# A change to a kernel

A Trainium2 kernel in raw Bass. Each change is traced through the code before it is run; then its result is given, and at the end why.

## The inputs

The reference program's inputs, by name, type and shape:

~~~text
x: float32 [8, 256, 128]
ctx_768: float32 [8, 256, 96]
L0_xattn_W_Q: float32 [128, 128]
L0_xattn_W_K: float32 [96, 128]
L0_xattn_W_V: float32 [96, 128]
L0_xattn_W_O: float32 [128, 128]
L0_xattn_ln_lat_g: float32 [128]
L0_xattn_ln_lat_b: float32 [128]
L0_xattn_ln_in_g: float32 [96]
L0_xattn_ln_in_b: float32 [96]
L0_ffn_W_r: float32 [128, 128]
L0_ffn_W_k: float32 [128, 128]
L0_ffn_W_v: float32 [128, 128]
L0_ffn_mu_r: float32 [128]
L0_ffn_mu_k: float32 [128]
L1_xattn_Wq: float32 [128, 128]
L1_xattn_bq: float32 [128]
L1_xattn_Wk: float32 [96, 128]
L1_xattn_bk: float32 [128]
L1_xattn_Wv: float32 [96, 128]
L1_xattn_bv: float32 [128]
L1_xattn_W1: float32 [128, 256]
L1_xattn_b1: float32 [256]
L1_xattn_W2: float32 [256, 128]
L1_xattn_b2: float32 [128]
L1_ffn_router_w: float32 [8, 128]
L1_ffn_w_gate: float32 [8, 256, 128]
L1_ffn_w_up: float32 [8, 256, 128]
L1_ffn_w_down: float32 [8, 128, 256]
L2_xattn_Wq: float32 [128, 128]
L2_xattn_bq: float32 [128]
L2_xattn_Wk: float32 [96, 128]
L2_xattn_bk: float32 [128]
L2_xattn_Wv: float32 [96, 128]
L2_xattn_bv: float32 [128]
L2_xattn_Wo: float32 [128, 128]
L2_xattn_bo: float32 [128]
L2_ffn_ln_g: float32 [128]
L2_ffn_ln_b: float32 [128]
L2_ffn_rW: float32 [128, 8]
L2_ffn_rb: float32 [8]
L2_ffn_W1: float32 [8, 128, 256]
L2_ffn_b1: float32 [8, 256]
L2_ffn_W2: float32 [8, 256, 128]
L2_ffn_b2: float32 [8, 128]
L3_xattn_ln1_g: float32 [128]
L3_xattn_ln1_b: float32 [128]
L3_xattn_ln2_g: float32 [96]
L3_xattn_ln2_b: float32 [96]
L3_xattn_Wq: float32 [128, 128]
L3_xattn_bq: float32 [128]
L3_xattn_Wk: float32 [96, 128]
L3_xattn_bk: float32 [128]
L3_xattn_Wv: float32 [96, 128]
L3_xattn_bv: float32 [128]
L3_xattn_Wo: float32 [128, 128]
L3_xattn_bo: float32 [128]
L3_ffn_gate_w: float32 [8, 128]
L3_ffn_w1: float32 [8, 128, 128]
L3_ffn_w2: float32 [8, 128, 128]
L3_ffn_w3: float32 [8, 128, 128]
L3_ffn_w1s: float32 [1, 128, 128]
L3_ffn_w2s: float32 [1, 128, 128]
L3_ffn_w3s: float32 [1, 128, 128]
~~~

## The kernel

This version passes the check below. Parts that the changes do not touch are left out, as marked.

~~~python
from contextlib import ExitStack
import math
import concourse.bass as bass
from concourse import mybir
import numpy as np
F32 = mybir.dt.float32
BF16 = mybir.dt.bfloat16
I32 = mybir.dt.int32
ALU = mybir.AluOpType
ACT = mybir.ActivationFunctionType
AX = mybir.AxisListType.X
P = 128
B = 8
T = 256
D = 128
C = 96
NT = B * T // P
# ... lines 18 to 20 left out
BT = BLK // P
# ... lines 22 to 30 left out
PACKS = {
    "consts": [("ident", 128), ("index", 8), ("upper", 128), ("iota", 128), ("earlier", 64), ("fulls", 8)],
    "att0": [("wq", 128), ("wk", 128), ("wv", 128), ("xg", 1), ("xb", 1), ("cg", 1), ("cb", 1), ("wo", 128)],
    "ffn0": [("wr", 128), ("wk", 128), ("wv", 128), ("mur", 1), ("muk", 1)],
    "att1": [("wq", 128), ("wk", 128), ("wv", 128), ("bq", 1), ("bk", 1), ("bv", 256),
             ("w1", 256), ("b1", 2), ("w2", 256), ("bo", 128)],
    "moe1": [("router", 8), ("experts", 6144)],
    "att2": [("wq", 128), ("wk", 128), ("wv", 128), ("bq", 1), ("bk", 1), ("bv", 128), ("wo", 128), ("bo", 128),
             ("later", 128)],
    "moe2": [("router", 8), ("rb", 8), ("xg", 1), ("xb", 1), ("experts", 4096)],
    "att3": [("wq", 128), ("wk", 128), ("wv", 128), ("bq", 1), ("bk", 1), ("bv", 128), ("wo", 128), ("bo", 128),
             ("xg", 1), ("xb", 1), ("cg", 1), ("cb", 1)],
    "moe3": [("router", 8), ("w1", 9 * 128), ("w3", 9 * 128), ("w2", 9 * 128)],
}
STAGES = [s for s in PACKS if s != "consts"]
ATT = ("att0", "att1", "att2")
FLOWS = {"att0": ("att0", "att1"), "att2": ("att2",)}
EARLY = ("att2", 0)
EARLY_BEATS = [(), (), (), (0, 1), (2, 3), (4, 5), (6,), (7,)]
MOE = ("moe1", "moe2", "moe3")
SORTED = ("moe1", "moe2")
EXPERT = {"moe1": 768, "moe2": 512}
PARTS = 2
FIRST_PART = 4
PART = (range(0, 2 * FIRST_PART), range(2 * FIRST_PART, NT))
NORMED = {"moe1": (range(0, 8), range(8, 14), range(14, NT)), "moe2": (range(0, 6), range(6, 8), range(8, 14), range(14, NT))}
CHUNKS = {"moe1": ((0, 1, 2, 3), (4, 5, 6, 7), (8, 9, 10, 11), (12, 13), (14, 15)),
          "moe2": ((0, 1, 2, 3), (4, 5), (6, 7), (8, 9, 10, 11), (12, 13), (14, 15))}
TURN_BANKS = {"moe1": (4, 4, 0, 1, 5), "moe2": (4, 4, 4, 0, 1, 5), "att3": (6, 0, 0, 0), "moe3": (0, 1, 0, 6)}
def part_tiles(g):
    return E + (2 * P * len(PART[g]) - E) // P
PART_AT = (0, part_tiles(0))
TILES = (part_tiles(0), part_tiles(1))
ALL_TILES = sum(TILES)
AHEAD = 6
KEPT = 4
BACK = 16
SORT_STEPS = {
    "moe1": {"stats": ((-1, 3), (2, 3)), "rstd": ((-1, 4), (2, 4)), "norm": ((-1, 8), (2, 6)),
# ... lines 70 to 79 stand in the diff
ZEROINGS = len(ZERO_STEPS) + 1
SORT_BEATS = {"logits": -1, "top": -2, "exp": -1, "first": -1, "second": 0, "mark": 0, "rank": 0, "weigh": 1,
              "place": 2, "load": 3}
EARLY_TILES = (33, 34, 36, 37, 39, 41, 43, 45)
JOIN_TILES = {"moe1": (30, 32, 33, 34, 36, 38, 40, 42), "moe2": (29, 31, 33, 35, 37, 39, 41, 43)}
PLUS_TILES = range(5, 5 + NT)
JOIN_STEPS = {0: (8,), 1: (9, 10, 11), 2: (12,), 3: (13, 14, 15)}
LAST_TILES = {"stats": 36, "norm": 39, "turn": 40}
FETCHED_EARLY = 4
IN_FLIGHT = 3
REGISTERS = 3
SEND_TILE = 4
FETCH_TILE = 25
ROW_BEATS = {8: [1, 2, 3, 4, 4, 5, 5, 6], 16: [1 + u for u in range(16)]}
MAX_CHAIN = {8: (0, 2, 2), 16: (0, 3, 3)}
RING = 8
GROUP = 4
STRIP = P // GROUP
REGIONS = 2
COL_BEAT = {8: 3, 16: 6}
GROUP_LAG = 5
VALUE_BEAT = 4
NORM_BEAT = {8: 4, 16: 7}
PLACE_BEAT = {8: 5, 16: 7}
MIX_BEATS = {"stats": (5, 5), "rstd": (6, 6), "norm": (7, 10), "turn": (3, 5), "turned": (4, 6), "rk": (6, 10), "gate": (7, 11),
             "gated": (5, 6), "mixed": (6, 7)}
CHAIN = ("turn", "finish", "turn_o", "ot", "proj", "hid", "proj2", "residual")
CHAIN_BEATS = {8: (1, 2, 4, 5, 6, None, None, 7), 16: (1, 2, 4, 5, 6, 7, 9, 10)}
H = HEADS
PER_BATCH = {s: (1, 8) for s in ATT}
PER_MIX = {"ffn0": (1, 8)}
ALL_ATT = {s: (1, 8) for s in (*ATT, "att3")}
AT_ONCE = ("moe1", "moe2", "att3", "moe3")
GROUPS = {"moe1": PART, "moe2": PART, "att3": tuple(range(t, t + BT) for t in range(0, NT, BT)),
          "moe3": (range(0, NT - BT), range(NT - BT, NT))}
ROUTE_STEPS = {"moe1": 41, "moe2": 42, "moe3": 17}
NORM_GROUPS = {s: (len(NORMED[s] if s in SORTED else GROUPS[s]), 1) for s in AT_ONCE}
CHUNKED = {s: (len(CHUNKS[s]), 1) for s in SORTED}
PER_TILE = {s: (ALL_TILES, 1) for s in SORTED}
EVENTS = {
# ... lines 120 to 124 left out
    "zt_psum": {**PER_BATCH, **{s: (4, 1) for s in AT_ONCE}, **CHUNKED, "att3": (8, 1)},
    "zt_ready": {**PER_BATCH, **{s: (4, 1) for s in AT_ONCE}, **CHUNKED, "att3": (8, 1)},
    "x_plus": {"moe2": (2 + NT, 1)},
# ... lines 128 to 130 left out
    "v_psum": ALL_ATT,
# ... lines 132 to 219 left out
def build(nc, args, out):
    counts = Counts()
    done = counts.done
    with ExitStack() as ctx:
        def sb(name, shape, dt=F32):
            return ctx.enter_context(nc.sbuf_tensor(name, shape, dt))
        sem = {name: ctx.enter_context(nc.semaphore(name)) for name in EVENTS}
# ... lines 227 to 246 left out
        ctx_sb = sb("ctx_sb", [P, NT, C])
        ctxt_sb = sb("ctxt_sb", [C, B * T])
# ... lines 249 to 253 left out
        def par(stage, name, rows=P):
            at = 0
            for n, w in PACKS[stage]:
                if n == name:
                    return pack[stage][0:rows, at:at + w]
                at += w
            raise KeyError(name)
# ... lines 261 to 265 left out
        stats = sb("stats", [P, NT, 6])
        moments = sb("moments", [P, NT, 2])
        var_eps = sb("var_eps", [P, 2, NT])
        rstd = sb("rstd", [P, 2, NT])
# ... lines 270 to 272 left out
        ct = sb("ct", [C, 2, T])
# ... lines 274 to 312 left out
        place = sb("place", [P, 2, len(PART[0])])
# ... lines 314 to 319 left out
        turned = ht[:, 1, 1, :].rearrange("p (n c) -> p n c", n=2)
# ... lines 321 to 344 left out
        ps = ctx.enter_context(nc.psum_tensor("ps", [P, 8, 512], F32))
# ... lines 346 to 353 left out
        def max_chain(link):
            return lambda s: [row_beats(s)[-1] + MAX_CHAIN[H[s]]["split turn copy".split().index(link)]]
# ... lines 356 to 406 left out
        def logits_at(s, tiles):
            if s in SORTED:
                first = GROUPS[s][0 if tiles[0] in GROUPS[s][0] else 1][0]
                bank = TURN if s == "moe2" and first == 0 else SIDE
                return ps[:, bank, (tiles[0] - first) * E:(tiles[-1] + 1 - first) * E]
            bank = SIDE if tiles[0] in GROUPS[s][1] else 1 if s == "moe3" else 5
# ... lines 413 to 417 left out
        def last_chunk(s, g):
            return [i for i, chunk in enumerate(chunks_of(s)) if chunk[-1] <= GROUPS[s][g][-1]][-1]
# ... lines 420 to 423 left out
        def context_event(i):
            return 2 * i + 1
# ... lines 426 to 434 left out
        def wait(eng, name, stage, b, k=None):
            value = done(name, stage, b, k)
            if isinstance(value, int) and value <= 0:
                return
            eng.wait_ge(sem[name], value)
# ... lines 440 to 453 left out
        def ranks_at(s, g):
            n = len(GROUPS[s][g])
            bank, at = ((TURN if s == "moe2" else SIDE, P), (5, 0))[g]
# ... lines 457 to 496 left out
        def _(sp):
# ... lines 498 to 510 left out
            def load_tile(s, j):
                g, (i, landed) = part_of(j), ring(s, j, AHEAD)
                if j == PART_AT[g]:
                    for k in range(IN_FLIGHT):
                        sp.wait_ge(sent[k], sends_of(s, GROUPS[s][g][-1] + 1, k))
# ... lines 516 to 546 left out
            for flow in FLOWS:
                if flow == "att2":
                    pass_tiles("moe1")
                for g, heads, (s, p), (sm, m), (sa, a), (sd, d), (sn, n) in steps_of(flow):
# ... lines 551 to 569 left out
                    if (s, p) == EARLY:
                        wait(sp, "y_psum", "moe1", 0)
                        sp.dma_start(pack["moe2"][:, 0:cols["moe2"]], args["moe2"]).then_inc(loaded["moe2"], 16)
# ... lines 573 to 581 left out
            pass_tiles("moe2")
            wait(sp, "y_psum", "moe2", 0)
            sp.dma_start(pack["moe3"][:, 0:cols["moe3"]], args["moe3"]).then_inc(loaded["moe3"], 16)
            def spread(first, last):
                at = slice(first * BLK, (last + 1) * BLK)
# ... lines 587 to 610 left out
        def _(dve):
# ... lines 612 to 619 left out
            def take_stats(s, n, context):
# ... lines 621 to 628 left out
                for t in range(2):
                    last = dve.bn_stats(stats[:, t, :], x_sb[:, 2 * n + t, :])
                if context:
                    for t in range(2):
                        last = dve.bn_stats(stats[:, 2 + t, :], ctx_sb[:, 2 * n + t, :])
                last.then_inc(sem["stats_taken"], 1)
                wait(dve, "stats_taken", s, n)
                for t in range(4 if context else 2):
                    last = dve.bn_aggr(moments[:, t, :], stats[:, t, :])
                last.then_inc(sem["moments_ready"], 1)
            def apply_norm(s, n, context):
                wait(dve, "rstd_ready", s, n)
                wait(dve, "moments_ready", s, n)
                wait(dve, "zt_psum", s, n - 1)
                for t in range(2):
                    last = dve.tensor_scalar(z[:, t, :], x_sb[:, 2 * n + t, :], moments[:, t, 0:1], rstd[:, 0, t:t + 1],
                                             ALU.subtract, ALU.mult)
                if context:
                    for t in range(2):
                        cn = ctx_sb[:, 2 * n + t, :]
                        last = dve.tensor_scalar(cn, cn, moments[:, 2 + t, 0:1], rstd[:, 0, 2 + t:3 + t],
                                                 ALU.subtract, ALU.mult)
                last.then_inc(sem["z_ready"], 1)
            def stats_all(s, g, tiles):
# ... lines 653 to 659 left out
                for t in tiles:
                    last = dve.bn_stats(stats[:, t, :], x_sb[:, t, :])
                last.then_inc(sem["stats_taken"], 1)
                moments_all(s, g, tiles)
            def moments_all(s, g, tiles):
                wait(dve, "stats_taken", s, 0, g)
                for t in tiles:
                    last = dve.bn_aggr(moments[:, t, :], stats[:, t, :])
                last.then_inc(sem["moments_ready"], 1)
            def apply_all(s, g, tiles):
                wait(dve, "moments_ready", s, 0, g)
                wait(dve, "rstd_ready", s, 0, g)
                wait(dve, "zt_psum", before(s), 99)
                for t in tiles:
                    last = dve.tensor_scalar(z[:, t, :], x_sb[:, t, :], moments[:, t, 0:1], rstd[:, 0, t:t + 1],
                                             ALU.subtract, ALU.mult)
                    if t in [chunk[-1] for chunk in chunks_of(s)]:
                        last.then_inc(sem["z_ready"], 1)
            def keep_of_norm(s):
                r1 = rstd[:, 1, :]
# ... lines 680 to 695 left out
            def residual(s, d):
                bias = s != "att0"
                wait(dve, "proj_psum", s, d)
                if bias:
                    wait(dve, "xb_ready", s, d)
                base = xb[:, :, :] if bias else x_sb[:, 2 * d:2 * d + 2, :]
# ... lines 702 to 704 left out
            def place_values(s, p):
                nh, dh = H[s], D // H[s]
                wait(dve, "v_psum", s, p)
# ... lines 708 to 724 left out
            def beat(flow, step, u):
# ... lines 726 to 730 left out
                if u == mix_at("stats", heads) and f is not None:
# ... lines 732 to 748 left out
                if f is not None and u == mix_at("norm", heads):
# ... lines 750 to 762 left out
                if nxt in SORTED:
                    for i, tiles in enumerate(NORMED[nxt][:-1]):
                        if (tail, u) == SORT_STEPS[nxt]["stats"][i]:
                            stats_all(nxt, i, tiles)
                        if (tail, u) == SORT_STEPS[nxt]["norm"][i]:
                            apply_all(nxt, i, tiles)
                    if sort_at(nxt, "top", tail, u):
                        route_logits(nxt, 0)
                    if sort_at(nxt, "first", tail, u):
                        route_pick(nxt, 0, (0,))
                    if sort_at(nxt, "second", tail, u):
                        route_pick(nxt, 0, (1,))
                    if sort_at(nxt, "mark", tail, u):
                        mark_picks(nxt, 0)
                    if sort_at(nxt, "place", tail, u):
                        for part in range(2):
                            place_tokens(nxt, 0, part)
                    if sort_at(nxt, "weigh", tail, u):
# ... lines 781 to 785 left out
            def attention(flow):
                first = FLOWS[flow][0]
                nxt = after(FLOWS[flow][-1])
                dve.wait_ge(loaded[first], 16)
                if (first, 0) != EARLY:
                    take_stats(first, 0, first == "att0")
                    apply_norm(first, 0, first == "att0")
# ... lines 793 to 827 left out
                wait(dve, "mix_scaled", "ffn0", 0, 0)
                for n in ("wk", "wr"):
                    last = dve.tensor_tensor(mix_w[n][:, 0, :], par("ffn0", n), mix_w[n][:, 1, :], ALU.subtract)
                last.then_inc(sem["mix_scaled"], 1)
            def single_head():
                s = "att3"
                dve.wait_ge(loaded[s], 16)
                for step in range(B + 2):
                    p, m, d = step, step - 1, step - 2
                    if step == 0:
                        apply_all(s, 1, GROUPS[s][1])
                    if valid(m):
                        wait(dve, "s_psum", s, m)
                        dve.tensor_reduce(negmax[:, :, 0:1].rearrange("p t h -> p (t h)"),
                                          ps[:, 2, :].rearrange("p (t k) -> p t k", t=2), AX, ALU.max, negate=True)\
                            .then_inc(sem["smax_ready"], 1)
                    if step >= 3 and 2 * (step - 3) in GROUPS["moe3"][0]:
                        wait(dve, "x_updated", s, step - 3)
                        for t in range(2 * (step - 3), 2 * (step - 3) + 2):
                            last = dve.bn_stats(stats[:, t, :], x_sb[:, t, :])
                        if step == B:
                            last.then_inc(sem["stats_taken"], 1)
                    if step == B:
                        moments_all("moe3", 0, GROUPS["moe3"][0])
                    if valid(p):
                        wait(dve, "v_psum", s, p)
                        wait(dve, "pv_psum", s, p - 3)
                        bv = par(s, "bv").unsqueeze(1).to_broadcast([P, 2, D])
                        dve.tensor_tensor(v2[:, p % 3, :, :], ps[:, 1, 0:2 * D].rearrange("p (t c) -> p t c", t=2), bv,
                                          ALU.add).then_inc(sem["v_ready"], 1)
                    if valid(d):
                        wait(dve, "rden_ready", s, d)
                        wait(dve, "pv_psum", s, d)
                        wait(dve, "ot_psum", s, d - 1)
                        for t in range(2):
                            last = dve.tensor_scalar(o[:, t, :], ps[:, 4, t * D:(t + 1) * D], rden3[:, d % 2, t:t + 1], None,
                                                     ALU.mult)
                        last.then_inc(sem["o_ready"], 1)
# ... lines 866 to 871 stand in the diff
                        dve.tensor_tensor(x_sb[:, 2 * d:2 * d + 2, :], ps[:, 6, 0:2 * D].rearrange("p (t c) -> p t c", t=2),
                                          xb[:, :, :], ALU.add).then_inc(sem["x_updated"], 1)
# ... lines 874 to 881 stand in the diff
                        apply_all("moe3", 0, GROUPS["moe3"][0])
                    if step == B + 1:
                        route_logits("moe3", 0)
            steps_taken = {}
            def router_of(s, g):
                ts = slice(GROUPS[s][g][0], GROUPS[s][g][-1] + 1)
                n = len(GROUPS[s][g])
                def chain(ins):
                    k = steps_taken.get(s, 0)
                    ins.then_inc(sem["route_steps"], 1)
                    wait(dve, "route_steps", s, 0, k)
                    steps_taken[s] = k + 1
                def over(a):
                    return a.unsqueeze(2).to_broadcast([P, n, E])
                return (chain, over, index8.unsqueeze(1).to_broadcast([P, n, E]), lg[:, ts, :],
                        [r[:, ts, :] for r in rt], [r[:, ts] for r in rs], weights[:, ts, :])
            def route_logits(s, g):
                chain, over, idx, lgg, rtg, rsg, wg = router_of(s, g)
                lp = logits_at(s, GROUPS[s][g]).rearrange("p (n e) -> p n e", e=E)
                wait(dve, "logits_psum", s, 0, g)
                if s == "moe2":
                    rb = par(s, "rb").unsqueeze(1).to_broadcast([P, len(GROUPS[s][g]), E])
                    chain(dve.tensor_tensor(lgg, lp, rb, ALU.add))
                else:
                    chain(dve.tensor_copy(lgg, lp))
                chain(dve.tensor_reduce(rsg[0], lgg, AX, ALU.max))
                dve.tensor_tensor(rtg[0], lgg, over(rsg[0]), ALU.subtract).then_inc(sem["route_exp_in"], 1)
            def route_pick(s, g, rounds=(0, 1), piece=None):
                chain, over, idx, e_all, rtg, rsg, wg = router_of(s, g)
                for r in rounds:
                    src = e_all if r == 0 else rtg[0]
                    if piece != 1:
                        if r == 0:
                            wait(dve, "route_exp", s, 0, g)
                            chain(dve.tensor_reduce(rsg[0], e_all, AX, ALU.add))
                            chain(dve.reciprocal(rsg[3], rsg[0]))
                        chain(dve.tensor_reduce(rsg[1], src, AX, ALU.max))
                        chain(dve.tensor_tensor(rtg[1], src, over(rsg[1]), ALU.is_equal))
# ... lines 920 to 926 left out
            def route_weights(s, g):
# ... lines 928 to 932 left out
                else:
                    chain(dve.tensor_tensor(rtg[2], rtg[2], over(rsg[3]), ALU.mult))
                    chain(dve.tensor_reduce(rsg[0], rtg[2], AX, ALU.add))
                    if s == "moe2":
# ... lines 937 to 942 left out
            def mark_picks(s, g):
# ... lines 944 to 946 left out
                n = len(GROUPS[s][g])
# ... lines 948 to 950 left out
            def place_tokens(s, g, part):
                chain, over, idx, e_all, rtg, rsg, wg = router_of(s, g)
                tiles, at = GROUPS[s][g], lists_of(s)
# ... lines 954 to 970 left out
                if part == 1:
# ... lines 972 to 974 left out
                    chain(dve.tensor_reduce(place[:, :, 0:n], each, AX, ALU.add))
                    dve.tensor_copy(placed[:, :, ts], place[:, :, 0:n]).then_inc(sem["placed_ready"], 1)
# ... lines 977 to 986 left out
            def join_outputs(s, t):
                if s == "moe2":
# ... lines 989 to 997 left out
            def beside_tile(s, j):
                at = SORT_BEATS
                if j == at["top"]:
                    route_logits(s, 1)
                if j == at["first"]:
                    route_pick(s, 1, (0,))
                if j == at["second"]:
                    route_pick(s, 1, (1,))
                if j == at["mark"]:
                    mark_picks(s, 1)
                if j == at["weigh"]:
                    route_weights(s, 1)
                if j == at["place"]:
                    place_tokens(s, 1, 0)
                    place_tokens(s, 1, 1)
                if j == at["load"]:
                    place_tokens(s, 1, 2)
            def beside_later_tile(s, j):
                if s == "moe2" and j == PLUS_TILES[0]:
                    keep_of_norm(s)
                if s == "moe2" and j in PLUS_TILES:
# ... lines 1019 to 1021 left out
                if s == "moe2":
                    if j == LAST_TILES["stats"]:
                        dve.wait_ge(loaded["att3"], 16)
                        stats_all("att3", 0, GROUPS["att3"][0])
                    if j == LAST_TILES["norm"]:
                        apply_all("att3", 0, GROUPS["att3"][0])
                elif j in EARLY_TILES:
                    beside_last_tiles(EARLY_TILES.index(j))
            def beside_last_tiles(e):
                first = EARLY[0]
                if e == 0:
                    dve.wait_ge(loaded[first], 16)
                    take_stats(first, 0, False)
                if e == 1:
                    apply_norm(first, 0, False)
                for u in EARLY_BEATS[e]:
                    beat(first, next(steps_of(first)), u)
            def sorted_tiles(s):
                for j in range(-2, ALL_TILES + 1):
                    beside_tile(s, j)
                    if s == "moe2" and 0 <= j < ALL_TILES:
                        dve.wait_ge(sem["ht_psum"], done("ht_psum", s, 0, j))
                        dve.wait_ge(sem["y_psum"], done("y_psum", s, 0, j - 2)) if j >= 2 else None
                        dve.tensor_copy(turned[:, j % 2, :], ps[:, 3, 0:T]).then_inc(sem["ht_ready"], 1)
# ... lines 1046 to 1070 left out
            def experts(s):
                dve.wait_ge(loaded[s], 16)
                if s in SORTED:
                    stats_all(s, len(NORMED[s]) - 1, NORMED[s][-1])
                    apply_all(s, len(NORMED[s]) - 1, NORMED[s][-1])
                    sorted_tiles(s)
                    if s == "moe2":
                        stats_all("att3", 1, GROUPS["att3"][1])
# ... lines 1079 to 1081 left out
                stats_all(s, 1, GROUPS[s][1])
                apply_all(s, 1, GROUPS[s][1])
# ... lines 1084 to 1113 left out
        def _(pool):
            pool.wait_ge(const_ready, 1)
            def make_rstd_all(s, g, tiles):
                wait(pool, "moments_ready", s, 0, g)
                wait(pool, "z_ready", before(s), 99)
                wait(pool, "x_plus", "moe2", 99) if s == "att3" else None
                ts = slice(tiles[0], tiles[-1] + 1)
                a, b = (1.0 + EPS, EPS * EPS) if s in ("moe2", "att3") else (1.0, EPS)
                last = pool.tensor_scalar(var_eps[:, 0, ts], moments[:, ts, 1], a, b, ALU.mult, ALU.add)
                rows = 1
                if s == "moe2":
# ... lines 1125 to 1128 left out
                pool.tensor_tensor(rstd[:, 0:rows, ts], var_eps[:, 0:rows, ts], neghalf[:, 0:rows, ts], ALU.pow)\
                    .then_inc(sem["rstd_ready"], 1)
            def make_rstd(s, n, context):
# ... lines 1132 to 1141 left out
                pool.tensor_tensor(rstd[:, 0, 0:c], var_eps[:, 0, 0:c], neghalf[:, 0, 0:c], ALU.pow)\
# ... lines 1143 to 1175 left out
            def attention(flow):
                first = FLOWS[flow][0]
                nxt = after(FLOWS[flow][-1])
                make_rstd(first, 0, first == "att0") if (first, 0) != EARLY else None
                pad_values() if first == "att0" else None
                total = B * len(FLOWS[flow])
                for tail, heads, (s, p), (sm, m), (sa, a), (sd, d), (sn, n) in steps_of(flow):
# ... lines 1183 to 1185 left out
                    for u in range(heads):
                        if u == 0 and valid(n):
                            make_rstd(sn, n, sn == "att0")
                        if u == mix_at("rstd", heads) and f is not None:
# ... lines 1190 to 1208 left out
                        for i in range(len(NORMED[nxt]) - 1) if nxt in SORTED else ():
                            if (tail, u) == SORT_STEPS[nxt]["rstd"][i]:
                                make_rstd_all(nxt, i, NORMED[nxt][i])
                        n, odd = divmod(H[s] * tail + u - SEND_FROM[nxt], SEND_EVERY[nxt]) if nxt in SORTED else (0, 1)
                        if nxt in SORTED and not odd and 0 <= n < 2 * len(GROUPS[nxt][0]):
# ... lines 1214 to 1232 left out
            def send_row(s, g, t, k):
                n = 2 * (t - GROUPS[s][g][0]) + k
# ... lines 1235 to 1248 left out
            def fetch_output(s, t, k):
                g = int(t in GROUPS[s][1])
                if t == GROUPS[s][g][0] and k == 0:
# ... lines 1252 to 1264 left out
            def sorted_tiles(s):
# ... lines 1266 to 1268 left out
                for t in GROUPS[s][1]:
                    for k in range(2):
                        send_row(s, 1, t, k)
                for t in range(2 * FETCHED_EARLY):
# ... lines 1273 to 1276 left out
                    if s == "moe2" and t == 6:
                        pool.wait_ge(loaded["att3"], 16)
                        make_rstd_all("att3", 0, GROUPS["att3"][0])
# ... lines 1280 to 1291 left out
            for s in STAGES:
# ... lines 1293 to 1300 left out
                if s == "att3":
                    make_rstd_all(s, 1, GROUPS[s][1])
                    for t in range(2 * FETCHED_EARLY, NT):
                        for k in range(2):
                            fetch_output("moe2", t, k)
                        if t == 11:
                            add_bias(s, 0)
                        if t == 13:
                            make_rstd_all(s, 2, GROUPS[s][2])
                            add_bias(s, 1)
                    add_bias(s, 2)
                    make_rstd_all(s, 3, GROUPS[s][3])
                    for d in range(3, B):
                        if d == B - 2:
                            make_rstd_all("moe3", 0, GROUPS["moe3"][0])
                        add_bias(s, d)
                else:
                    make_rstd_all(s, 1, GROUPS[s][1])
        @block.scalar
        def _(act):
            act.wait_ge(const_ready, 1)
            def copy_turned(s, p):
                wait(act, "zt_psum", s, p)
                wait(act, "qk_psum", s, p - 1)
                dst = zt[:, 0, 1:1 + T]
                if s == "att0":
                    wait(act, "v_psum", s, p - 1)
                    nc.scalar.activation(dst, ps[:, TURN, 0:T], ACT.Identity, bias=par(s, "xb"), scale=par(s, "xg"))
                    last = nc.scalar.activation(ct[:, 0, :], ps[0:C, TURN, T:2 * T], ACT.Identity, bias=par(s, "cb", C),
                                                scale=par(s, "cg", C))
                else:
                    last = nc.scalar.activation(dst, ps[:, qk_bank(s, p), 0:T], ACT.Copy)
                last.then_inc(sem["zt_ready"], 1)
            def copy_all(s, chunks=range(4)):
                if chunks[0] == 0:
                    act.wait_ge(loaded[s], 16)
                for i in chunks:
                    wait(act, "zt_psum", s, 0, turn_event(s, i))
# ... lines 1339 to 1342 left out
                    if s in ("moe2", "att3"):
                        last = nc.scalar.activation(dst, src, ACT.Identity, bias=par(s, "xb"), scale=par(s, "xg"))
                    else:
                        last = nc.scalar.activation(dst, src, ACT.Copy)
                    last.then_inc(sem["zt_ready"], 1)
# ... lines 1348 to 1351 left out
            def fill_ones(i):
                ones = stack[i][MAXROW:MAXROW + 3, :, 1, :].bitcast(F32)
                half = neghalf[MAXROW:MAXROW + 3, 0, 0:1].unsqueeze(2).to_broadcast([3, 16, T // 2])
                nc.scalar.activation(ones, half, ACT.Copy, scale=-2.0 * TWO_ONES).then_inc(maxrow_ones, 1)
            def beat(flow, step, u):
# ... lines 1357 to 1359 left out
                if nxt in SORTED:
                    if (tail, u) in SORT_STEPS[nxt]["turned"]:
                        copy_all(nxt, [SORT_STEPS[nxt]["turned"].index((tail, u))])
                    if sort_at(nxt, "exp", tail, u):
                        route_exp(nxt, 0)
                if u == mix_at("turned", heads) and f1 is not None:
# ... lines 1366 to 1369 left out
                if u == mix_at("turned", heads) and f2 is not None:
                    wait(act, "val_psum", "ffn0", f2)
                    wait(act, "gated", "ffn0", f2 - 1)
                    nc.scalar.activation(val, ps[:, TURN, T:2 * T], ACT.Copy, scale=0.5).then_inc(sem["val_ready"], 1)
                if u == mix_at("gate", heads) and f1 is not None:
# ... lines 1375 to 1378 left out
                    nc.scalar.activation(tanh, ps[:, SIDE, T:2 * T], ACT.Tanh, scale=0.5)\
                        .then_inc(sem["gate_ready"], 1)
                for st, b, h in due(flow, step, u, "a", column_beats):
                    i = slot(st, b, h)
                    scale = float(D // H[st]) ** -0.5
                    wait(act, "cols_psum", st, b, h)
                    wait_ring(act, st, b, h)
                    nc.scalar.activation(exps[:, i, :], ps[:, 2 + h % 2, :], ACT.Exp, scale=scale)\
# ... lines 1387 to 1399 left out
                for st, b, _ in due(flow, step, u, "d", chain("hid")):
                    if st == "att1":
                        wait(act, "hid_psum", st, b)
                        wait(act, "proj_psum", st, b - 1)
                        for c in range(2):
                            last = nc.scalar.activation(hid[:, c, :], ps[:, TURN, c * T:(c + 1) * T], ACT.Relu,
                                                        bias=par(st, "b1")[:, c:c + 1])
# ... lines 1407 to 1411 left out
                if u == 0 and valid(p):
# ... lines 1413 to 1417 left out
                    else:
                        nc.scalar.activation(qk[:, 0, :], ps[:, qk_bank(s, p), 0:T], ACT.Identity, bias=par(s, "bq"))
                        nc.scalar.activation(qk[:, 1, :], ps[:, qk_bank(s, p), T:2 * T], ACT.Identity, bias=par(s, "bk"))\
                            .then_inc(sem["qk_ready"], 1)
                if flow == "att0" and s == "att0" and p < 3 and u == 1:
                    fill_stacks(p)
            def attention(flow):
                first = FLOWS[flow][0]
                nxt = after(FLOWS[flow][-1])
                act.wait_ge(loaded[first], 16)
                copy_turned(first, 0) if (first, 0) != EARLY else None
                total = B * len(FLOWS[flow])
                for step in steps_of(flow):
                    tail, heads, (s, p), (sm, m), (sa, a), (sd, d), (sn, n) = step
                    f, f1, f2 = mix_step(flow, tail + total)
                    if valid(n) and n == 0:
                        act.wait_ge(loaded[sn], 16)
                    for u in range(heads) if (s, p) != EARLY else ():
                        beat(flow, step, u)
            def copy_max(s, m):
                wait(act, "maxt_psum", s, m)
                if (s, m) != ("att0", 0):
                    prev_s, prev_b = (s, m - 1) if m else (ATT[ATT.index(s) - 1], B - 1)
                    act.wait_ge(maxrow_in[buf(prev_s, prev_b)], maxrow_total(prev_s, prev_b))
                rows = 3 * H[s]
                nc.scalar.activation(maxt[0:rows, :], ps[0:rows, SIDE, T:T + T // 2].bitcast(BF16), ACT.Copy)\
                    .then_inc(sem["maxt_ready"], 1)
            def route_exp(s, g):
                ts = slice(GROUPS[s][g][0], GROUPS[s][g][-1] + 1)
                wait(act, "route_exp_in", s, 0, g)
                nc.scalar.activation(lg[:, ts, :], rt[0][:, ts, :], ACT.Exp).then_inc(sem["route_exp"], 1)
            def copy_weights(s, i):
                wait(act, "wt_psum", s, 0, i)
                nc.scalar.activation(wt[:, i * BLK:(i + 1) * BLK], ps[0:E, wt_bank(s, i), :], ACT.Copy)\
                    .then_inc(sem["wt_ready"], 1)
            def beside_first_block(s, e):
                if e == 0:
                    for i in range(NBLK - 1):
                        copy_weights(s, i)
                    copy_all(s, range(3, 4))
                if e == 2:
                    route_exp(s, 1)
                if e == 5:
                    copy_weights(s, NBLK - 1)
# ... lines 1462 to 1476 stand in the diff
                        nc.scalar.activation(qk[:, 1, :], ps[:, 0, T:2 * T], ACT.Identity, bias=par(s, "bk"))\
# ... lines 1478 to 1483 stand in the diff
                        nc.scalar.activation(pt[:, :], ps[:, 3, :], ACT.Copy).then_inc(sem["pt_ready"], 1)
                    if step == B + 1:
                        copy_all("moe3", range(3))
                    if valid(m):
                        wait(act, "smax_ready", s, m)
                        nc.scalar.activation(nbias[:, :], negmax[:, :, 0:1].rearrange("p t h -> p (t h)"), ACT.Copy,
                                             scale=scale).then_inc(sem["nbias_ready"], 1)
                        wait(act, "nbias_ready", s, m)
                        wait(act, "pt_psum", s, m - 1)
                        for t in range(2):
                            last = nc.scalar.activation(prob[:, t, :], ps[:, 2, t * T:(t + 1) * T], ACT.Exp,
                                                        bias=nbias[:, t:t + 1], scale=scale,
                                                        accum_out=den3[:, m % 2, t:t + 1])
                        last.then_inc(sem["p_ready"], 1)
                    if valid(d):
                        wait(act, "ot_psum", s, d)
                        wait(act, "proj_psum", s, d - 1)
                        nc.scalar.activation(ot[:, :], ps[:, 5, 0:T], ACT.Copy).then_inc(sem["ot_ready"], 1)
                    if step == B + 1:
                        route_exp("moe3", 0)
            def beside_last_tiles(e):
                first = EARLY[0]
                if e == 2:
                    act.wait_ge(loaded[first], 16)
                    copy_turned(first, 0)
                for u in EARLY_BEATS[e]:
                    beat(first, next(steps_of(first)), u)
                if e == E - 1:
                    copy_turned(first, 1)
            def sorted_tiles(s):
                copy_all(s, [len(CHUNKS[s]) - 1])
                if s == "moe1":
                    gated_tiles(s)
                else:
                    gelu_tiles(s)
            def gated_tiles(s):
                for j in range(-2, ALL_TILES):
                    if 0 <= j + 2 < ALL_TILES:
                        act.wait_ge(sem["taken_psum"], done("taken_psum", s, 0, j + 2))
# ... lines 1523 to 1529 left out
                    if 0 <= j:
                        act.wait_ge(sem["ht_psum"], done("ht_psum", s, 0, j))
                        act.wait_ge(sem["y_psum"], done("y_psum", s, 0, j - 2)) if j >= 2 else None
                        nc.scalar.activation(turned[:, j % 2, :], ps[:, 3, 0:T], ACT.Copy).then_inc(sem["ht_ready"], 1)
                    if j == SORT_BEATS["exp"]:
# ... lines 1535 to 1537 left out
            def gelu_tiles(s):
                for j in range(-2, ALL_TILES):
                    if 0 <= j + 2 < ALL_TILES:
                        act.wait_ge(sem["taken_psum"], done("taken_psum", s, 0, j + 2))
                        act.wait_ge(sem["up_psum"], done("up_psum", s, 0, j)) if j >= 0 else None
                        nc.scalar.activation(taken_t[:, j % 2, :], ps[:, 2, 0:P], ACT.Identity, bias=par(s, "xb"),
                                             scale=par(s, "xg")).then_inc(sem["taken_ready"], 1)
# ... lines 1545 to 1549 left out
                    if j == SORT_BEATS["exp"]:
                        route_exp(s, 1)
                    if j == LAST_TILES["turn"] + 1:
# ... lines 1553 to 1575 left out
        def _(pe):
            pe.wait_ge(const_ready, 1)
            def turn(s, p):
# ... lines 1579 to 1581 left out
                if s == "att0":
                    for t in range(2):
                        last = pe.transpose(ps[0:C, TURN, T + t * P:T + (t + 1) * P], ctx_sb[:, 2 * p + t, :], ident)
                last.then_inc(sem["zt_psum"], 1)
            def turn_all(s, chunks=range(4)):
                for i in chunks:
                    wait(pe, "z_ready", s, 0, i)
                    if s == "moe3" and i == 2:
                        wait(pe, "zt_ready", s, 0, 0)
                    if s in SORTED and i and turn_bank(s, i) == turn_bank(s, i - 1):
                        wait(pe, "zt_ready", s, 0, i - 1)
                    for k, t in enumerate(chunks_of(s)[i]):
                        last = pe.transpose(ps[:, turn_bank(s, i), k * P:(k + 1) * P], z[:, t, :], ident)
                    last.then_inc(sem["zt_psum"], 1)
            def logits(s, g, tiles=None):
                pe.wait_ge(loaded[s], 16)
                tiles = GROUPS[s][g] if tiles is None else tiles
                chunk = [i for i, c in enumerate(chunks_of(s)) if tiles[-1] in c][0]
                wait(pe, "zt_ready", s, 0, chunk)
# ... lines 1601 to 1603 left out
                if tiles[-1] == GROUPS[s][g][-1]:
# ... lines 1605 to 1612 left out
            def beside_first_block(s, e):
# ... lines 1614 to 1617 left out
                if e == 1:
                    wait(pe, "wt_ready", s, 0, NBLK - 2)
                    logits(s, 1)
# ... lines 1621 to 1686 left out
            def beat(flow, step, u):
# ... lines 1688 to 1690 left out
                kv = ct[:, 0, :] if s == "att0" else ctxt_sb[:, p % B * T:(p % B + 1) * T]
# ... lines 1692 to 1695 left out
                if u == 0 and valid(p):
                    wait(pe, "zt_ready", s, p)
                    wait(pe, "hid_ready", sd, d - 1) if sd == "att1" and valid(d - 1) else None
                    pe.matmul(ps[:, qk_bank(s, p), 0:T], par(s, "wq"), zt[:, 0, 1:1 + T], start=True, stop=True)
                    pe.matmul(ps[:, qk_bank(s, p), T:2 * T], par(s, "wk", C), kv, start=True, stop=True)\
                        .then_inc(sem["qk_psum"], 1)
                for st, b, _ in due(flow, step, u, "d", chain("turn")):
# ... lines 1703 to 1705 left out
                if u == mix_at("turn", heads) and (f1 is not None or f2 is not None):
                    wait(pe, "qk_ready", s, p)
                if u == mix_at("turn", heads) and f2 is not None:
# ... lines 1709 to 1713 left out
                if u == mix_at("turn", heads) and f1 is not None:
# ... lines 1715 to 1718 left out
                for st, b, _ in due(flow, step, u, "d", chain("proj")):
                    if st == "att1":
                        wait(pe, "zt_ready", sn, n)
                        wait(pe, "zt_ready", nxt, 0, 1) if b == B - 4 else None
# ... lines 1723 to 1729 left out
                if u == VALUE_BEAT and valid(p):
                    wait(pe, "maxt_ready", sa, a)
                    for t in range(2):
                        last = pe.matmul(ps[:, SIDE, t * D:(t + 1) * D], kv[:, t * P:(t + 1) * P],
                                         par(s, "wv", C), start=True, stop=True)
                    last.then_inc(sem["v_psum"], 1)
                if u == mix_at("rk", heads) and f1 is not None:
                    wait(pe, "mix_scaled", "ffn0", 0)
                    wait(pe, "mix_zt_ready", "ffn0", f1)
                    wait(pe, "v_ready", s, p)
                    for now in range(2):
                        pe.matmul(ps[:, SIDE, 0:T], mix_w["wk"][:, now, :], zt[:, 1, now:now + T],
                                  start=(now == 0), stop=(now == 1), skip_group_check=True)
                    for t in range(2):
                        for now in range(2):
                            last = pe.matmul(ps[:, SIDE, T + t * D:T + (t + 1) * D],
                                             zt[:, 1, now + t * P:now + (t + 1) * P], mix_w["wr"][:, now, :],
                                             start=(now == 0), stop=(now == 1), skip_group_check=True)
                    last.then_inc(sem["rk_psum"], 1)
                for st, b, _ in due(flow, step, u, "d", chain("proj2")):
                    if st == "att1":
                        wait(pe, "hid_ready", st, b)
                        for t in range(2):
                            for c in range(2):
                                last = pe.matmul(ps[:, ND, (2 + t) * D:(3 + t) * D], hid[:, c, t * P:(t + 1) * P],
                                                 par(st, "w2")[:, c * P:(c + 1) * P], start=(c == 0), stop=(c == 1))
                        last.then_inc(sem["proj_psum"], 1)
                for st, b, _ in due(flow, step, u, "m", max_chain("turn")):
                    if u < VALUE_BEAT:
                        wait(pe, "v_ready", sm, m)
                        wait(pe, "gate_ready", "ffn0", f2) if f2 is not None else None
                    else:
                        wait(pe, "v_ready", s, p)
                        wait(pe, "gate_ready", "ffn0", f1) if f1 is not None else None
                    turn_max(st, b)
                if valid(n) and u == NORM_BEAT[heads] + 2 and (s, p) != EARLY:
                    wait(pe, "qk_ready", s, p)
                    wait(pe, "val_ready", "ffn0", f2) if f2 is not None else None
                    wait(pe, "mix_zt_ready", "ffn0", f1) if f1 is not None else None
# ... lines 1769 to 1775 stand in the diff
                            wait(pe, "max_done", FLOWS[flow][-1], 99)
                        turn_all(nxt, [SORT_STEPS[nxt]["turn"].index((tail, u))])
                    if sort_at(nxt, "logits", tail, u):
                        wait(pe, "v_ready", FLOWS[flow][-1], 99)
                        logits(nxt, 0)
                    if sort_at(nxt, "rank", tail, u):
                        rank_tokens(nxt, 0)
                    if sort_at(nxt, "logits2", tail, u):
                        logits(nxt, 1, NORMED[nxt][-2])
                    if sort_at(nxt, "load", tail, u):
                        load_experts(nxt, slice(0, REGISTERS))
                for st, b, j in due(flow, step, u, "a", group_beats):
                    averages(st, b, j)
            def attention(flow):
                first = FLOWS[flow][0]
                nxt = after(FLOWS[flow][-1])
                pe.wait_ge(loaded[first], 16)
                turn(first, 0) if (first, 0) != EARLY else None
                total = B * len(FLOWS[flow])
                for step in steps_of(flow):
                    tail, heads, (s, p), (sm, m), (sa, a), (sd, d), (sn, n) = step
                    f, f1, f2 = mix_step(flow, tail + total)
                    if valid(p) and p == 0:
                        pe.wait_ge(loaded[s], 16)
                        if s == "att1":
                            pe.wait_ge(loaded["ctxt"], 16)
                    if f1 == 0:
                        pe.wait_ge(loaded["ffn0"], 16)
                    for u in range(heads) if (s, p) != EARLY else ():
                        beat(flow, step, u)
            def single_head():
                s = "att3"
                def turn_context(i):
                    wait(pe, "zt_ready", s, 0, context_event(i - 1)) if i else None
                    for t in range(4):
                        last = pe.transpose(ps[0:C, 7, t * P:(t + 1) * P], ctx_sb[:, 4 * i + t, :], ident)
                    last.then_inc(sem["zt_psum"], 1)
                turn_context(0)
                for step in range(B + 2):
                    p, m, d = step, step - 1, step - 2
                    if valid(p):
                        wait(pe, "zt_ready", s, 0, context_event(p // 2))
                        wait(pe, "qk_ready", s, p - 1)
                        pe.matmul(ps[:, 0, 0:T], par(s, "wq"), zt[:, p, 1:1 + T], start=True, stop=True)
                        pe.matmul(ps[:, 0, T:2 * T], par(s, "wk", C), ct[:, p % 2, :], start=True, stop=True)\
# ... lines 1821 to 1831 left out
                    if valid(p):
                        wait(pe, "v_ready", s, p - 1)
                        for t in range(2):
                            last = pe.matmul(ps[:, 1, t * D:(t + 1) * D], ct[:, p % 2, t * P:(t + 1) * P],
                                             par(s, "wv", C), start=True, stop=True)
                        last.then_inc(sem["v_psum"], 1)
# ... lines 1838 to 1862 left out
                    if step == B + 1:
                        logits("moe3", 0)
            def beside_last_tiles(e):
                first = EARLY[0]
                if e == 2:
                    pe.wait_ge(loaded[first], 16)
                    turn(first, 0)
                for u in EARLY_BEATS[e]:
                    beat(first, next(steps_of(first)), u)
                if e == E - 1:
                    wait(pe, "qk_ready", first, 0)
                    turn(first, 1)
            def rank_tokens(s, g):
                n = len(GROUPS[s][g])
# ... lines 1877 to 1892 left out
            def sorted_tiles(s):
                turn_all(s, [len(CHUNKS[s]) - 1])
                if s == "moe2":
                    pe.wait_ge(bias_in, 3 * 16)
                for j in range(-2, ALL_TILES + 2):
# ... lines 1898 to 1903 left out
                    if 0 <= j + 1 < ALL_TILES:
# ... lines 1905 to 1910 left out
                        if s == "moe2":
# ... lines 1912 to 1922 left out
                    if 0 <= j - 1 < ALL_TILES:
# ... lines 1924 to 1926 left out
                        for c in range(2):
                            last = pe.matmul(ps[:, 4, 0:D], turned[:, (j - 1) % 2, c * P:(c + 1) * P],
                                             par(s, "experts")[:, bass.ds(at + (up_width(s) + c * D), D)], start=(c == 0),
                                             stop=(c == 1 and s == "moe1"))
                        if s == "moe2":
# ... lines 1932 to 1934 left out
                    if j == SORT_BEATS["logits"]:
                        logits(s, 1, NORMED[s][-1])
                    if j == SORT_BEATS["rank"]:
# ... lines 1938 to 1940 left out
                    if s == "moe2" and j == LAST_TILES["turn"]:
# ... lines 1942 to 1991 left out
def columns(inputs):
# ... lines 1993 to 2003 left out
    def att(s, name, bias=True):
# ... lines 2005 to 2019 left out
    got["att0"] = {"wq": heads_last(f[n + "W_Q"], "att0"), "wk": heads_last(f[n + "W_K"], "att0"), "wv": f[n + "W_V"],
                   "xg": col(f[n + "ln_lat_g"]), "xb": col(f[n + "ln_lat_b"]),
                   "cg": col(f[n + "ln_in_g"]), "cb": col(f[n + "ln_in_b"]), "wo": f[n + "W_O"]}
# ... lines 2023 to 2036 left out
    got["moe2"] = {"router": f[n + "rW"], "rb": row(f[n + "rb"]), "xg": col(f[n + "ln_g"]), "xb": col(f[n + "ln_b"]),
# ... lines 2038 to 2041 left out
    got["att3"] = {**att("att3", n), "wo": f[n + "Wo"], "bo": row(f[n + "bo"]),
                   "xg": col(f[n + "ln1_g"]), "xb": col(f[n + "ln1_b"]),
                   "cg": col(f[n + "ln2_g"]), "cb": col(f[n + "ln2_b"])}
# ... lines 2045 to 2057 left out
def kernel(**inputs):
# ... lines 2059 to 2061 left out
    ctx = np.asarray(inputs["ctx_768"]).reshape(B * T, C)
# ... lines 2063 to 2071 left out
~~~

## The check

Each version is built for the chip and then run in the instruction-level simulator with its race detector on. The run must end, and the outputs must be finite and agree with the reference within bounds. A version can fail by a data race, a semaphore race, a deadlock, NaN or inf, wrong values, a read of memory that it has not written, or a refusal by the build. The simulator fills memory that was never written with NaN and refuses most reads of bytes that still belong to an earlier tile.

## Change 1, to the kernel above

~~~diff
--- before.py
+++ after.py
@@ -70,10 +70,10 @@
              "turn": ((-1, 10), (-1, 12), (2, 13), (2, 15)), "turned": ((-1, 11), (-1, 13), (3, 0), (3, 1)),
              "logits": (-1, 15), "top": (0, 1), "exp": (0, 2), "first": (0, 4), "second": (0, 6), "mark": (0, 8), "rank": (0, 9),
              "place": (0, 11), "weigh": (1, 12), "load": (2, 6), "logits2": (3, 3)},
-    "moe2": {"stats": ((-2, 5), (-1, 5), (2, 5)), "rstd": ((-2, 6), (-1, 5), (2, 5)), "norm": ((-2, 7), (-1, 6), (3, 5)),
-             "turn": ((-1, 1), (-1, 3), (-1, 7), (3, 5), (3, 6)), "turned": ((-1, 2), (-1, 4), (0, 0), (3, 5), (3, 6)),
-             "logits": (0, 1), "top": (0, 2), "exp": (0, 3), "first": (0, 4), "second": (0, 5), "mark": (0, 6), "rank": (0, 7),
-             "place": (1, 0), "weigh": (1, 3), "load": (2, 3), "logits2": (3, 7)}}
+    "moe2": {"stats": ((-2, 5), (-1, 5), (2, 5)), "rstd": ((-2, 7), (-1, 7), (2, 5)), "norm": ((-1, 0), (0, 0), (3, 5)),
+             "turn": ((-1, 2), (-1, 4), (0, 1), (3, 5), (3, 6)), "turned": ((-1, 3), (-1, 5), (0, 2), (3, 6), (3, 7)),
+             "logits": (0, 2), "top": (0, 3), "exp": (0, 4), "first": (0, 5), "second": (0, 6), "mark": (0, 7), "rank": (1, 0),
+             "place": (1, 1), "weigh": (1, 3), "load": (2, 3), "logits2": (3, 7)}}
 SEND_FROM = {"moe1": 14, "moe2": 9}
 SEND_EVERY = {"moe1": 2, "moe2": 1}
 ZERO_STEPS = range(-14, -2)
@@ -866,6 +866,8 @@
                     if valid(m):
                         wait(dve, "p_ready", s, m)
                         dve.reciprocal(rden3[:, m % 2, :], den3[:, m % 2, :]).then_inc(sem["rden_ready"], 1)
+                    if step in (2, 4):
+                        apply_all(s, step // 2 + 1, GROUPS[s][step // 2 + 1])
                     if valid(d):
                         wait(dve, "proj_psum", s, d)
                         wait(dve, "xb_ready", s, d)
@@ -874,8 +876,6 @@
                     if step in JOIN_STEPS:
                         for t in JOIN_STEPS[step]:
                             join_outputs("moe2", t)
-                    if step in (2, 4):
-                        apply_all(s, step // 2 + 1, GROUPS[s][step // 2 + 1])
                     if step in (1, 3):
                         stats_all(s, step // 2 + 2, GROUPS[s][step // 2 + 2])
                     if step == B:
@@ -1462,15 +1462,17 @@
             def single_head():
                 s = "att3"
                 scale = float(D) ** -0.5
+                def copy_context(i):
+                    wait(act, "zt_psum", s, 0, context_event(i))
+                    wait(act, "v_psum", s, 2 * i - 1)
+                    nc.scalar.activation(ct[:, :, :], ps[0:C, 7, :].rearrange("p (b t) -> p b t", b=2),
+                                         ACT.Identity, bias=par(s, "cb", C), scale=par(s, "cg", C))\
+                        .then_inc(sem["zt_ready"], 1)
                 for step in range(B + 2):
                     p, m, d = step, step - 1, step - 2
                     if valid(p):
-                        if p % 2 == 0:
-                            wait(act, "zt_psum", s, 0, context_event(p // 2))
-                            wait(act, "v_psum", s, p - 1)
-                            nc.scalar.activation(ct[:, :, :], ps[0:C, 7, :].rearrange("p (b t) -> p b t", b=2),
-                                                 ACT.Identity, bias=par(s, "cb", C), scale=par(s, "cg", C))\
-                                .then_inc(sem["zt_ready"], 1)
+                        if p == 0:
+                            copy_context(0)
                         wait(act, "qk_psum", s, p)
                         wait(act, "s_psum", s, p - 1)
                         nc.scalar.activation(qk[:, 0, :], ps[:, 0, 0:T], ACT.Identity, bias=par(s, "bq"))
@@ -1478,6 +1480,7 @@
                             .then_inc(sem["qk_ready"], 1)
                         if p % 2 == 1 and p < B - 1:
                             copy_all(s, [p // 2 + 1])
+                            copy_context(p // 2 + 1)
                     if valid(d):
                         wait(act, "pt_psum", s, d)
                         wait(act, "pv_psum", s, d - 1)
@@ -1769,7 +1772,7 @@
                     turn(sn, n)
                 if nxt in SORTED:
                     if (tail, u) in SORT_STEPS[nxt]["turn"]:
-                        if tail < 0:
+                        if tail <= 0:
                             wait(pe, "qk_ready", FLOWS[flow][-1], 99)
                             wait(pe, "hid_ready", "att1", B - 5) if nxt == "moe1" else None
                         else:
~~~

### Trace

1. Inventory, in diff order.
   - Hunk 1: `SORT_STEPS["moe2"]` gives new beats for rstd, norm, turn, turned and the routing up to place. It touches `rstd`, `z`, bank 4, bank `TURN`, `zt_psum`, `zt_ready` and `route_steps`.
   - Hunks 2 and 3: in att3, `apply_all(s, 2 or 3)` moves before the residual of `d` on Vector.
   - Hunks 4 and 5: `copy_context` replaces the inline copy. Contexts 1 to 3 are copied at steps 1, 3, 5 instead of 2, 4, 6. They touch `ct`, bank 7 and `zt_ready`.
   - Hunk 6: PE's condition becomes `tail <= 0`.

2. First moe2 norm. Are the moments and `rstd` ready at (-1,0)? Stats stay at (-2,5), Pool computes rstd at (-2,7), and `apply_all` waits `moments_ready` and `rstd_ready`. It also waits `zt_psum` for `before(s)`, 99. The last att2 turn, n=7, falls at beat NORM_BEAT+2 = 6 of tail -2 if n runs one ahead of p, so the PE can pass it without moe2's norm. No cycle here.

3. Second norm, tiles 6 and 7. Stats (-1,5), Pool rstd (-1,7), Vector norm (0,0), PE turn (0,1), Scalar turned (0,2), PE logits (0,2). Every producer is at an earlier beat, except turned and logits, which share a beat on different engines. Logits waits `zt_ready` of chunk 2. The Scalar copy waits only on the turn at (0,1), which PE has already issued.

4. Bank 4 for chunks 0, 1, 2: turns at (-1,2), (-1,4), (0,1), copies at (-1,3), (-1,5), (0,2). `turn_all` waits `zt_ready` of i-1 because the banks are equal. For chunk 2 that is the copy at (-1,5), earlier than the turn. The bank's former use is closed by `wait(pe, "qk_ready", ..., 99)`, which p=7 at tail -1, beat 0 satisfies.

5. Hunk 6: does `tail <= 0` remove a needed wait? moe1's turns lie at tails -1 and 2, so none changes. moe2's only tail 0 turn is (0,1), formerly (-1,7), already under the `qk_ready` branch. With the old condition it would ask for `max_done`; the guard is thus the same as for the passing chunk 2. The later turns (3,5) and (3,6) keep `max_done`. Their banks are 0 and 1.

6. Turned for chunks 3 and 4 goes to (3,6), (3,7), each one beat after its turn. `logits2` at (3,7) waits `zt_ready` of chunk 4, supplied by Scalar at the same beat without a PE item behind it. Order of increments is unchanged.

7. Routing of group 0: logits (0,2), top (0,3), exp (0,4), first (0,5), second (0,6), mark (0,7), rank (1,0), place (1,1), weigh (1,3). The Vector order is unchanged, so the `route_steps` numbering made by `steps_taken` stays 0, 1, 2 and onward. Exp lands after top and before first, guarded by `route_exp_in` and `route_exp`.

8. Bank `TURN` holds both logits and ranks. Could an att2 chain step overwrite them before Vector reads? The entries of `CHAIN_BEATS[8]` for finish, turn_o and ot are 2, 4 and 5; the lines that turn them into beats are left out. Logits are now read at (0,3), and turn_o of a batch follows its finish. If turn_o uses `TURN` and waits only for finish, nothing printed orders the read before it. Its bank and waits are left out, as is the place of finish within the beat. This remains a risk, not a shown fault. Ranks are written at (1,0) and read at (1,1).

9. Pool sends start at 8*1+1-9 = 0, thus (1,1), the beat of place. Place needs PE's rank at (1,0), with no printed need of Pool's send. The send's wait lines are left out; a delay is the visible effect, not a cycle.

10. Hunks 2 and 3, step 2. Apply of group 2 needs Pool's rstd at t == 13. Does Pool reach it without Vector's residual 0? Pool fetches 8 to 11, then `add_bias(s, 0)`, then 12 and 13, then `make_rstd_all(s, 2, ...)` before `add_bias(s, 1)`. With BACK = 16 and two slots for each tile, a fetch of 13 would need join 5, done in moe2. Stats of group 2 are at step 1. Residual 0 is not required.

11. Step 4. `add_bias(s, 2)` precedes rstd of group 3 and plausibly needs `x_updated` 1. Residual 1 is at step 3, before apply 3. Fetches 14 and 15 would need joins 6 and 7, done in moe2. Stats 3 are at step 3 after joins 13 to 15. The order holds, and tiles 8 to 15 of `z` are not the rows that residual 0 or 2 alters in `x_sb`.

12. Context copy at step 1: `wait(act, "v_psum", s, 1)`, then a write of both halves of `ct`. PE's qk(1) and v(1) are the last readers of the old pair. qk(1) precedes v(1), and the Trainium skill states that matmuls complete in program order, so the wait covers both. At step 3 it is v 3, at step 5 v 5. The initial call has 2*0-1 = -1, as before.

13. Event order: chunk 1 is event 2, context 1 is `2 * i + 1` = 3, and Scalar still increments in that order. At steps 3 and 5 the pairs are 4, 5 and 6, 7, totalling 8. The next use waits `context_event(p // 2)`, which matches.

14. Can the earlier copy deadlock? At step 3 Scalar now waits v(3) and context turn 2 before copying `pt` for d=1. PE's v(3) needs only `v_ready` 2, from Vector's step 2. Context turn 2 must be issued no later than step 3, since PE's step 4 starts by waiting for its copy. If it stood after PE's pv(1), which needs `pt_ready` 1, both engines would stick. Turn chunk 2 already has to precede that, as `copy_all` stood before the `pt` copy. The PE place of `turn_context` is in lines left out. Being the next `zt_psum` event after the chunk turn, it is likely beside it.

15. Legality: `copy_context` keeps the same operands, [96, 2, 256] from bank 7 to `ct`, and no memory is added.

16. Weighing: no printed fault. The riskiest access is the earlier write of `ct`, closed by `wait(act, "v_psum", s, 2 * i - 1)`. Residual risks, in order, are a deadlock through the unseen place of `turn_context`, then a race on `TURN` after the read at (0,3). The forecast is a pass.

Verdict before the run: it passes the check (chance of passing: 69 in 100).

### Result

The version passed the check.

## Why change 1 passed

A near version deadlocked:

~~~text
DeadlockException: Deadlock detected!
simulate(): machine quiescent with 12 timeline(s) still parked — deadlock:
  Core 0: PE waits for DVE, DVE waits for PE.
  Core 0: PE is stuck at I-12285 (EventSemaphore, just before kernel.py:1597): max_done (Sem124) is 249 and must be >= 256. DVE I-2729 (TensorReduce, kernel.py:738) would add 1, but DVE is stuck at it; 6 more instructions would add to it.
  Core 0: DVE is stuck at I-2729 (TensorReduce, kernel.py:738): rows_psum (Sem123) is 249 and must be >= 250. PE I-12293 (Matmult, kernel.py:1643) would add 1, but comes 6 instructions after I-12285, where PE is stuck; 6 more instructions would add to it.
[cut]
~~~

From that version to this one:

~~~diff
--- before.py
+++ after.py
@@ -72,5 +72,5 @@
              "place": (0, 11), "weigh": (1, 12), "load": (2, 6), "logits2": (3, 3)},
     "moe2": {"stats": ((-2, 5), (-1, 5), (2, 5)), "rstd": ((-2, 7), (-1, 7), (2, 5)), "norm": ((-1, 0), (0, 0), (3, 5)),
-             "turn": ((-1, 2), (-1, 4), (0, 1), (3, 5), (3, 6)), "turned": ((-1, 2), (-1, 4), (0, 1), (3, 5), (3, 6)),
+             "turn": ((-1, 2), (-1, 4), (0, 1), (3, 5), (3, 6)), "turned": ((-1, 3), (-1, 5), (0, 2), (3, 6), (3, 7)),
              "logits": (0, 2), "top": (0, 3), "exp": (0, 4), "first": (0, 5), "second": (0, 6), "mark": (0, 7), "rank": (1, 0),
              "place": (1, 1), "weigh": (1, 3), "load": (2, 3), "logits2": (3, 7)}}
@@ -1773,5 +1773,5 @@
                 if nxt in SORTED:
                     if (tail, u) in SORT_STEPS[nxt]["turn"]:
-                        if tail < 0:
+                        if tail <= 0:
                             wait(pe, "qk_ready", FLOWS[flow][-1], 99)
                             wait(pe, "hid_ready", "att1", B - 5) if nxt == "moe1" else None
~~~

The easiest place to break is moe2's third transpose, moved from beat (-1, 7) to (0, 1). At tail 0 the old test `if tail < 0:` sends PE into `wait(pe, "max_done", FLOWS[flow][-1], 99)`, which asks for every row maximum of att2. The changed test `if tail <= 0:` keeps it on `wait(pe, "qk_ready", FLOWS[flow][-1], 99)`, whose last increment belongs to p=7 at tail -1, beat 0.

The near version kept `tail < 0`. In its message PE is stuck with `max_done` at 249, needing 256. DVE's TensorReduce I-2729 would add one, but needs `rows_psum` at 250. PE's Matmult I-12293 would supply that, but comes 6 instructions after I-12285, where PE is stuck. The missing 7 are I-2729 and 6 more. The printed `ROW_BEATS` for 8 heads, 1, 2, 3, 4, 4, 5, 5, 6, fits: likely only the last batch's first row had been issued by beat 1.

The deciding rule comes from the code and the message: PE must not wait for a full count whose remaining inputs stand later in its own order. The near diff's other hunk only moves Scalar copies, which the message does not name. The simulator pass settles nothing about the chip.

The trace in hindsight. The forecast was right. Step 5 decided it: it saw that (0, 1) would otherwise ask for `max_done`, but never asked whether that count could be reached there. It could not: 249 of 256. Step 16 then ranked the `ct` write above this wait.

Step 14 is false in "needs only `v_ready` 2": PE also has to pass qk(3), which waits for `context_event(1)` and `qk_ready` 2, before v(3).

Steps 8, 9, 10, 11 and 14 rested on left-out lines or guesses (turn_o's bank, the send waits, the fetch waits, `add_bias`, the place of `turn_context`), and step 3's "waits only on the turn" passes over left-out lines of `copy_all`. The pass settles, for the simulator, the doubted deadlock through `turn_context` and the doubted race on `TURN`.

To carry over. When a scheduled PE transpose moves past the point where a tail test picks its wait, recheck which branch it now takes, and whether the full count it asks for depends on matmuls that stand later in PE's own order.
